# A change to a kernel

A Trainium2 kernel in raw Bass. Each change is traced through the code before it is run; then its result is given, and at the end why.

## The inputs

From the reference program:

~~~python
kernel_name = 'mk_gnn_ffn_d2_gnn_r32_4585e9'
~~~

The reference program's inputs, by name, type and shape:

~~~text
x: float32 [3125, 256]
src: int32 [50000]
dst: int32 [50000]
edge_weight: float32 [50000]
L0_gnn_weight: float32 [256, 256]
L0_gnn_bias: float32 [256]
L0_ffn_sW1: float32 [256, 256]
L0_ffn_sb1: float32 [256]
L0_ffn_sW2: float32 [256, 128]
L0_ffn_sb2: float32 [128]
L0_ffn_sW3: float32 [128, 256]
L0_ffn_sb3: float32 [256]
L0_ffn_eW1: float32 [4, 256, 128]
L0_ffn_eb1: float32 [4, 128]
L0_ffn_eW2: float32 [4, 128, 64]
L0_ffn_eb2: float32 [4, 64]
L0_ffn_eW3: float32 [4, 64, 256]
L0_ffn_eb3: float32 [4, 256]
L0_ffn_gW: float32 [256, 4]
L0_ffn_gb: float32 [4]
L1_gnn_weight: float32 [4, 256, 64]
L1_gnn_att_src: float32 [1, 4, 64]
L1_gnn_att_dst: float32 [1, 4, 64]
L1_gnn_bias: float32 [256]
L1_ffn_router_w: float32 [32, 256]
L1_ffn_router_b: float32 [32]
L1_ffn_W1: float32 [32, 256, 64]
L1_ffn_b1: float32 [32, 64]
L1_ffn_W2: float32 [32, 64, 256]
L1_ffn_b2: float32 [32, 256]
~~~

## The kernel

This version passes the check below. Parts that the changes do not touch are left out, as marked.

~~~python
from contextlib import ExitStack
import concourse.bass as bass
from concourse import mybir
ALU = mybir.AluOpType
ACT = mybir.ActivationFunctionType
AX = mybir.AxisListType
F32 = mybir.dt.float32
BF16 = mybir.dt.bfloat16
I32 = mybir.dt.int32
LEVEL = 99
D = 256
NB = 25
BN = 125
N = NB * BN
EP = 125
EC = 400
E = EP * EC
SUB = 4
G = 128 * SUB
LOG_G = G.bit_length() - 1
IPH = 2
T = SUB * IPH
NI = -(-((E + NB * (G - 1)) // G) // (2 * IPH)) * 2 * IPH
PACK = 32
NH = NI // IPH
SC = 8
NSC = EC // SC
H = 4
C1 = 65
S0 = 257
SP = 258
S1 = H * C1 + H
SA = H * C1
CH = 5
# ... lines 35 to 41 stand in the diff
BALL = 1.0 - 1e-5
CLIP = 0.99999988079071044921875
BIG = 2.0 ** 100
SERIES_BELOW = 0.04
START = {"rank_free": 3, "hot_n_ready": 1, "ad_copied": 1, "xT_act": 1,
# ... lines 47 to 50 left out
class Count:
    def __init__(self, start=0):
        self.start, self.base, self.n = start, start, 0
    def next(self, k=1):
        self.n += k
        return self.base + self.n
# ... lines 57 to 63 left out
TURNS0 = (NH - 4) // 3
def edge_steps(engine, body, *counts):
    body(0, 0, lambda k: k // 3, NH - 1)
# ... lines 67 to 73 left out
    for n in range(1 + 3 * TURNS0, NH):
        body(n, n % 3, lambda k, n=n: (n + k) // 3, NH - 1 - n)
def unpacked(engine, pair):
    return [engine.snap(v).with_bounds(min_val=0, max_val=NB - 1) for v in (pair % PACK, pair // PACK)]
def gnn_moe_kernel(nc, x, src, dst, edge_weight, g0_w, g0_b, sW1, sb1, sW2, sb2, sW3, sb3, eW1, eb1, eW2, eb2,
# ... lines 79 to 84 left out
    with ctx:
# ... lines 86 to 94 left out
        acc_all = sb("acc_all", [128, NB * SA])
        tmp_all = sb("tmp_all", [128, NB * D])
        acc, tmp = acc_all[0:BN, :], tmp_all[0:BN, :]
        acc3 = acc.rearrange("p (b f) -> p b f", f=SA)
# ... lines 99 to 105 left out
        iota_row = sb("iota_row", [128, BN])
        ident = sb("ident", [128, 128])
        ident_b = sb("ident_b", [128, 128], BF16)
        before = sb("before", [EP, EP], BF16)
# ... lines 110 to 113 left out
        pad = sb("pad", [128, SUB, 4])
# ... lines 115 to 124 left out
        item_base = [sb(f"item_base{i}", [128, NI]) for i in range(2)]
        item_pair = [sb(f"item_pair{i}", [128, NH], I32) for i in range(2)]
# ... lines 127 to 139 left out
        work = sb("work", [128, WORK])
        at = [0]
        def cut(n, parts=128, dt=F32):
            v = work[0:parts, at[0]:at[0] + n]
            at[0] += n
            assert at[0] <= WORK, at[0]
            return v if dt is F32 else v.bitcast(dt)
# ... lines 147 to 151 left out
        ge = ge.rearrange("p (h t) -> p h t", t=EC)
        hot = acc[0:EP, 0:NB * EC // 2].bitcast(BF16)
        hot3 = hot.rearrange("p (h t) -> p h t", t=EC)
        at[0] = 0
# ... lines 156 to 161 stand in the diff
        es = [cut(T) for _ in range(16)]
        nd = [cut(T) for _ in range(3)]
        gram = [cut(T) for _ in range(3)]
        at[0] = 0
        far1 = [cut(T * S1).rearrange("p (j f) -> p j f", f=S1) for _ in range(3)]
        hot_e = [cut(T * BN).rearrange("p (j n) -> p j n", n=BN) for _ in range(3)]
        hot_n = [cut(T * 64, BN, BF16) for _ in range(3)]
        pen = [pay[0][:, :, :].rearrange("p t w -> p (t w)")[0:BN, i * T * 64:(i + 1) * T * 64].bitcast(BF16)
               for i in range(3)]
        ebuf = [cut(T * 2) for _ in range(3)]
        local1 = [cut(T) for _ in range(3)]
        ad = [cut(T * H).rearrange("p (j h) -> p j h", h=H) for _ in range(4)]
# ... lines 174 to 176 left out
        tile_max = [cut(T * H, BN).rearrange("p (j h) -> p j h", h=H) for _ in range(3)]
        half_max = [cut(IPH * H, BN).rearrange("p (k h) -> p k h", h=H) for _ in range(6)]
        mn_rest = [cut(IPH * H, BN).rearrange("p (k h) -> p k h", h=H) for _ in range(2)]
        keep = [cut(IPH * H, BN).rearrange("p (k h) -> p k h", h=H) for _ in range(3)]
        a_parts = cut(NB * H * 3 // 2, BN, BF16)
        a_rest = cut(NB * H, BN)
        node_e = cut(IPH * H * 3, BN, BF16).rearrange("p (k h s) -> p k h s", h=2 * H, s=3)
# ... lines 184 to 188 left out
        route = [cut(CH * 32, BN).rearrange("p (b e) -> p b e", e=32) for _ in range(6)]
        r1 = [cut(CH, BN) for _ in range(3)]
# ... lines 191 to 214 left out
        g1_s = sb("g1_s", [128, 2, SA + 2 * H])
        g1_b_s = sb("g1_b_s", [128, 256])
        rw_n, rw_T, rb_s = tmp_all[0:32, 0:D], sb("rw_T", [128, 2, 32]), sb("rb_s", [128, 32])
        b1_s, b2_s = sb("b1_s", [128, 16]), sb("b2_s", [32, 256])
        names = ("cleared edges_loaded x_loaded w0_loaded w1_loaded w2_loaded w3_loaded w4_loaded pads_written consts "
# ... lines 220 to 226 stand in the diff
        S = {n: sem(n) for n in names}
        block = ctx.enter_context(nc.Block())
        def wide(v, n):
            return v.unsqueeze(2).to_broadcast([v.shape[0], v.shape[1], n])
        @block.sync
        def _(sp):
            def load(to, of, signal):
                sp.dma_start(to, of, allow_slow_non_contiguous=True).then_inc(S[signal], 16)
            def row(v, parts):
                return v.unsqueeze(0).to_broadcast([parts, v.shape[0]])
            load(dst_i, dst.rearrange("(p t) -> p t", t=EC), "edges_loaded")
            load(next_i[0:EP - 1, :], dst[EC:E].rearrange("(p t) -> p t", t=EC)[:, 0:1], "edges_loaded")
            load(next_i[EP - 1:EP, :], dst[E - 1:E].unsqueeze(1), "edges_loaded")
# ... lines 240 to 245 left out
            load(buckets[0][E:E + G, :].rearrange("(p j) w -> p j w", j=SUB), pad[:, :, :], "pads_written")
            load(buckets[1][E:E + G, :].rearrange("(p j) w -> p j w", j=SUB), pad[:, :, 0:2], "pads_written")
# ... lines 248 to 257 left out
            load(sb2_s[:, :], sb2.unsqueeze(1), "w1_loaded")
# ... lines 259 to 268 left out
            def scatter_staging(which):
                wid = (4, 2)[which]
                staged, scattered = (("staged_", "scattered_"), ("staged1_", "scattered1_"))[which]
                flat = pay[which][:, :, :].rearrange("p t w -> p (t w)")
                def step(it, par):
                    sp.dma_start(stage_pos[par][:, :], pos[which][:, bass.ds((2 * it + par) * SC, SC)])\
                      .then_inc(S[f"{staged}{par}"], 16)
                    sp.dma_start(stage_pay[par][:, 0:SC * wid],
                                 flat[:, bass.ds((2 * it + par) * (SC * wid), SC * wid)])\
# ... lines 278 to 289 left out
            def item_loads(which, bufs, name, used):
                wid = (4, 2)[which]
                bucketed(which)
                sem_name, per = used
                def load_slot(n, slot, free=None):
                    firsts = [sp.value_load(item_first[which][0:1, bass.ds(n * IPH + k, 1)], min_val=0, max_val=E)
                              for k in range(IPH)]
                    if free is not None:
                        sp.wait_ge(S[sem_name], free * per)
                    for k in range(IPH):
                        sp.dma_start(bufs[slot][:, k * SUB * wid:(k + 1) * SUB * wid],
                                     buckets[which][bass.ds(firsts[k], G), :].rearrange("(p j) w -> p (j w)", j=SUB))\
                          .then_inc(S[f"{name}_{slot}"], 16)
                for n in range(3):
                    load_slot(n, n)
                with sp.Fori(1, NH // 3) as it:
                    for slot in range(3):
                        load_slot(it * 3 + slot, slot, it * 3 + slot - 2)
                for n in range(NH // 3 * 3, NH):
                    load_slot(n, n % 3, n - 2)
# ... lines 310 to 322 left out
            if LEVEL >= 2:
                sp.wait_ge(S["items_ready"], 2)
                item_loads(0, ebuf0, "ebuf0", ("coef_ready", 1))
            if LEVEL >= 4:
                sp.wait_ge(S["pos_ready"], 2)
# ... lines 328 to 334 stand in the diff
                    load(W1_s[:, k, :].rearrange("p (e h) -> p e h", h=64),
                         W1[:, 128 * k:128 * k + 128, :].rearrange("e p h -> p e h"), "w4_loaded")
                sp.wait_ge(S["tmp_free"], 1)
                load(W2_s[:, :, :], W2.rearrange("e h o -> (e h) o").rearrange("(m p) o -> p m o", p=128), "w4_loaded")
# ... lines 339 to 347 left out
        def _(pool):
# ... lines 349 to 360 left out
            pool.iota(iota_row[:, :], [[1, BN]], base=0, channel_multiplier=0, allow_small_or_imprecise_dtypes=True)
# ... lines 362 to 381 left out
            def scatter(which):
                wid = (4, 2)[which]
                staged, scattered = (("staged_", "scattered_"), ("staged1_", "scattered1_"))[which]
                with pool.Fori(0, NSC // 2) as it:
                    for par in range(2):
                        pool.wait_ge(S[f"{staged}{par}"], it * 32 + 32)
                        take_wait()
                        for c in range(SC):
                            pool.indirect_dma_start(
                                out=buckets[which], out_offset=bass.IndirectOffsetOnAxis(ap=stage_pos[par][:, c:c + 1], axis=0),
                                in_=stage_pay[par][:, c * wid:(c + 1) * wid], in_offset=None)\
                                .then_inc(S[f"{scattered}{par}"], 16)
            def gather(which, table, width, bufs, to, names, sums_base):
                wid = (4, 2)[which]
                pool.wait_ge(S[f"table{which}_written"], 16)
                def slot_rows(slot, landed, free=None):
                    pool.wait_ge(S[f"{names[0]}_{slot}"], landed)
                    if free is not None:
                        pool.wait_ge(S["sum_mm"], free + sums_base)
                    take_wait()
                    for j in range(T):
                        pool.indirect_dma_start(
                            out=to[slot][:, j, 0:width], out_offset=None, in_=table,
                            in_offset=bass.IndirectOffsetOnAxis(ap=bufs[slot].bitcast(I32)[:, j * wid:j * wid + 1], axis=0))\
                            .then_inc(S[f"{names[1]}_{slot}"], 16)
                for n in range(3):
                    slot_rows(n, 16 * IPH)
                with pool.Fori(1, NH // 3) as it:
                    for slot in range(3):
                        slot_rows(slot, it * (16 * IPH) + 16 * IPH, (it * 3 + slot - 2) * 2)
                for n in range(NH // 3 * 3, NH):
                    slot_rows(n % 3, 16 * IPH * (n // 3 + 1), (n - 2) * 2)
# ... lines 414 to 417 left out
            if LEVEL >= 2:
                gather(0, table0, S0, ebuf0, far0, ("ebuf0", "got0"), 0)
            if LEVEL >= 4:
                scatter(1)
            if LEVEL >= 6:
                gather(1, table1, S1, ebuf, far1, ("ebuf", "got"), 2 * NH)
        @block.tensor
        def _(pe):
# ... lines 426 to 437 left out
            def ranks(which):
                pe.wait_ge(S["hot_ready"], which + 1)
                with pe.Fori(0, NB // CH) as i:
                    for c in range(CH):
                        a, b = bank[2 * (c % 4)], bank[2 * (c % 4) + 1]
                        pe.wait_ge(S["rank_free"], i * CH + c + which * NB + (3 if c == 0 else 0))
                        r = hot[:, bass.ds((i * CH + c) * EC, EC)]
                        pe.matmul(a[:, 0:EC], ones_b[:, :], r, start=True, stop=True)
                        pe.matmul(b[0:EP, 0:EC], before[:, :], r, start=True, stop=True).then_inc(S["rank_mm"], 1)
            def turn0(n, slot):
                pe.wait_ge(S["hot_e_ready"], n + 1)
                pe.wait_ge(S["hot_n_ready"], n + 1)
                for j in range(T):
                    mm = pe.transpose(bank[0][:, :].bitcast(BF16)[0:BN, j * 128:(j + 1) * 128], hot_e0[slot][:, j, :],
                                      ident_b[:, :])
                mm.then_inc(S["turned"], 1)
            def turn(n, par):
                pe.wait_ge(S["hot_e_ready"], n + 1 + NH)
                pe.wait_ge(S["hot_n_ready"], n + 1 + NH)
                for j in range(T):
# ... lines 458 to 464 stand in the diff
                    mm = pe.matmul(bank[6 + k][0:BN, 0:SA], hot_e[slot][:, j, :], far1[slot][:, j, 0:SA],
                                   start=(jj == 0), stop=(jj == SUB - 1))
                mm.then_inc(S["sum_mm"], 1)
            def item_regs(which, n):
                return unpacked(pe, pe.value_load(item_pair[which][0:1, bass.ds(n, 1)], min_val=0, max_val=PACK * NB - PACK + NB - 1))
            def near_rows(n, slot, tiles, first=False):
                blocks = item_regs(0, n)
                if tiles[0] == 0:
                    pe.wait_ge(S["hot_n_ready"], n + 1 + 1)
                for j in tiles:
                    if j == 0 and not first:
                        pe.wait_ge(S["dot_read"], n * T)
                    elif j >= 5:
                        pe.wait_ge(S["dot_read"], n * T + (j - 4))
                    for q in range(3):
                        mm = pe.matmul(bank[1 + j % 5][:, 0:S0], hot_n0[slot][:, j * 128:(j + 1) * 128],
                                       parts0[q][:, bass.ds(blocks[j // SUB] * SP, S0)], start=(q == 0), stop=(q == 2))
                    mm.then_inc(S["dot_mm"], 1)
            FIRST_ROWS, LAST_ROWS = range(5), range(5, T)
            def edges0(n, slot, lap, left):
                if left >= 2:
                    turn0(n + 2, (slot + 2) % 3)
                if left >= 1:
                    near_rows(n + 1, (slot + 1) % 3, LAST_ROWS)
                if left >= 2:
                    near_rows(n + 2, (slot + 2) % 3, FIRST_ROWS)
                for k in range(IPH):
                    pe.wait_ge(S["hot_w_ready"], n * 2 + k + 1)
                    for jj in range(SUB):
                        j = k * SUB + jj
                        mm = pe.matmul(bank[6 + k][0:BN, 0:S0], hot_w[:, j, :], far0[slot][:, j, 0:S0],
                                       start=(jj == 0), stop=(jj == SUB - 1))
                    mm.then_inc(S["sum_mm"], 1)
            def own_scores(n, par):
                pe.wait_ge(S["top_ready"], n + 1)
                for j in range(T):
                    mm = pe.matmul(bank[3][:, j * 6 * H:(j + 1) * 6 * H], hot_n[par][:, j * 128:(j + 1) * 128],
                                   node_e[:, j // SUB, :, :].rearrange("p h s -> p (h s)"), start=(j == 0), stop=(j == T - 1), skip_group_check=True)
# ... lines 503 to 664 left out
            if LEVEL >= 5:
                pe.wait_ge(S["w_turn"], 2)
                with pe.Fori(0, NC) as i:
                    project(i, 2 * NC, 9 * NC + NC * CH, g1_s, SA + 2 * H)
            if LEVEL >= 6:
# ... lines 670 to 675 left out
                for k in range(IPH):
                    sums1(NH - 1, (NH - 1) % 3, k)
            if LEVEL >= 7:
                pe.wait_ge(S["w4_loaded"], 48)
                with pe.Fori(0, NC) as i:
                    experts1(i)
# ... lines 682 to 692 stand in the diff
            copy(g0_T[:, :, :].rearrange("p k n -> p (k n)"), bank[0][:, :])
            act.wait_ge(S["w_turned"], 2)
            copy(rw_T[:, :, :].rearrange("p k n -> p (k n)"), bank[1][:, 0:64]).then_inc(S["w_turn"], 1)
            serve(lambda: act.activation(tmp3, X, ACT.Square))
# ... lines 697 to 702 stand in the diff
            def hot_copies(n, par):
                act.wait_ge(S["turned"], n + 1 + NH)
                for q in range(2):
                    last = copy(hot_n[par][:, q * 512:(q + 1) * 512], bank[q][0:BN, :])
                last.then_inc(S["hot_n_ready"], 1)
                for q in range(2):
                    last = act.activation(pen[par][:, q * 512:(q + 1) * 512], bank[q][0:BN, :], ACT.Copy, scale=BIG, bias=-BIG)
                last.then_inc(S["pen_ready"], 1)
            def near_norms(n, slot, tiles):
                for j in tiles:
                    act.wait_ge(S["dot_mm"], n * T + (j + 1))
# ... lines 714 to 719 stand in the diff
                serve(lambda: act.activation(es[15], es[14], ACT.Ln))
                if left >= 2:
# ... lines 722 to 731 stand in the diff
                copy(adT, bank[2][:, :].bitcast(BF16)[0:3 * H, :]).then_inc(S["ad_copied"], 1)
            def xT_copies(i, base):
                act.wait_ge(S["stage_turned"], i + 1 + base + 1)
                for p, (b0, nb) in enumerate(PARTS):
                    last = copy(xT[:, 0, b0 * BN:(b0 + nb) * BN], bank[p][:, 0:nb * BN])
                last.then_inc(S["xT_act"], 1)
            def relus(i, base, per, which, n, to, bias):
                act.wait_ge(S["mm_act"], base + i * per + which + 1)
                act.activation(to, bank[4 + which % 2][:, 0:n], ACT.Relu, bias=bias).then_inc(S["read_act"], 1)
            def experts0(i):
                xT_copies(i, NC)
                serve(lambda: act.activation(route[3][:, :, 0:4], route[3][:, :, 0:4], ACT.Exp))
                serve(lambda: act.activation(route[5][:, :, 0:4], route[5][:, :, 0:4], ACT.Exp))
# ... lines 745 to 753 left out
            def experts1(i):
                xT_copies(i, 3 * NC)
                for p, (b0, nb) in enumerate(PARTS):
                    n = nb * BN
                    for m in range(16):
                        g = p * 16 + m
                        before_p = 2 * NC * CH + 9 * NC
                        if g >= 2:
# ... lines 762 to 769 stand in the diff
                edge_steps(act, edges0, (asked, 3))
            if LEVEL >= 3:
                serve(lambda: act.activation(tmp3, X, ACT.Square))
                serve(lambda: act.activation(sc[5][:, :], sc[5][:, :], ACT.Tanh))
                serve(lambda: act.activation(tmp3, X, ACT.Square))
                with act.Fori(0, NC) as i:
                    xT_copies(i, 0)
                serve(lambda: act.activation(tmp3, X, ACT.Square))
                serve(lambda: act.activation(sc[11][:, :], sc[11][:, :], ACT.Ln))
                serve(lambda: act.activation(sc[6][:, :], sc[6][:, :], ACT.Tanh))
                serve(lambda: act.activation(tmp3, X, ACT.Square))
                serve(lambda: act.activation(tmp3, X, ACT.Square))
                serve(lambda: act.activation(sc[11][:, :], sc[11][:, :], ACT.Ln))
                serve(lambda: act.activation(sc[6][:, :], sc[6][:, :], ACT.Tanh))
            if LEVEL >= 4:
                with act.Fori(0, NC) as i:
                    asked.enter(i, 2)
                    experts0(i)
                asked.leave(NC, 2)
            if LEVEL >= 5:
                with act.Fori(0, NC) as i:
                    xT_copies(i, 2 * NC)
# ... lines 792 to 799 stand in the diff
                with act.Fori(0, NC) as i:
                    experts1(i)
        @block.vector
        def _(dve):
            own, asked = Count(), Count()
            def do(ins, meanwhile=None):
                ins.then_inc(S["dve_step"], 1)
                count = own.next()
                if meanwhile:
                    meanwhile()
                dve.wait_ge(S["dve_step"], count)
            def ask(ins):
                ins.then_inc(S["ask"], 1)
                dve.wait_ge(S["answer"], asked.next())
# ... lines 814 to 816 left out
            def root(to, v, t, beside=None, meanwhile=None):
                for i in range(11):
# ... lines 819 to 822 left out
                    elif i % 3 == 2:
                        ins = dve.reciprocal(t, to)
# ... lines 825 to 848 left out
            def bucket(which):
                do(tt(ge, key[which].unsqueeze(1).to_broadcast([EP, NB + 1, EC]),
                      bounds[0:EP, :].unsqueeze(2).to_broadcast([EP, NB + 1, EC]), ALU.is_ge))
                tt(hot3, ge[:, 0:NB, :], ge[:, 1:NB + 1, :], ALU.subtract).then_inc(S["hot_ready"], 1)
# ... lines 853 to 886 left out
                do(tt(step[:, 0:NB - 1], base[:, 1:NB], base[:, 0:NB - 1], ALU.subtract))
                do(tt(item_ge, item_no[:, :].unsqueeze(2).to_broadcast([128, NI, NB]),
                      past[:, 1:].unsqueeze(1).to_broadcast([128, NI, NB]), ALU.is_ge))
                total(item_base[which][:, :], item_ge)
                do(tt(item_ge, item_ge, step[:, 0:NB].unsqueeze(1).to_broadcast([128, NI, NB]), ALU.mult))
# ... lines 892 to 894 left out
                do(ts(item_base[which][:, :], item_base[which][:, :], float(NB - 1), None, ALU.min))
                pair = item_base[which][:, :].rearrange("p (n k) -> p n k", k=IPH)
                do(stt(item_pair[which][:, :], pair[:, :, 1], float(PACK), pair[:, :, 0], ALU.mult, ALU.add))
                ts(item_base[which][:, :], item_base[which][:, :], float(BN), None, ALU.mult).then_inc(S["items_ready"], 1)
# ... lines 899 to 903 left out
            def norm_stats():
                with dve.Fori(0, NC) as i:
                    for b in range(CH):
                        last = dve.bn_stats(stats[:, bass.ds(i * (CH * 6) + b * 6, 6)], x_flat[:, bass.ds(i * (CH * D) + b * D, D)])
                    last.then_inc(S["stats_ready"], 1)
# ... lines 909 to 913 left out
                do(tt(sc[2][:, :], st[:, :, 1], st[:, :, 4], ALU.subtract))
# ... lines 915 to 919 left out
                do(dve.reciprocal(sc[4][:, :], sc[2][:, :]))
            def normed_rows(to, i):
                for b in range(CH):
                    last = ts(to(b), x_flat[:, bass.ds(i * (CH * D) + b * D, D)], sc[0][:, bass.ds(i * CH + b, 1)],
                              sc[4][:, bass.ds(i * CH + b, 1)], ALU.add, ALU.mult)
                return last
# ... lines 926 to 928 left out
            with dve.Fori(0, NC) as i:
                normed_rows(lambda b: rows_flat[:, bass.ds(i * (CH * S1) + b * S1, D)], i).then_inc(S["rows_ready"], 1)
            dve.wait_ge(S["rows_ready"], NC)
            ask(dve.memset(marks[:, 15:16], 0.0))
# ... lines 933 to 936 left out
            do(dve.tensor_tensor_reduce(out=junk_b[:, :], in0=ball[:, :], in1=ball[:, :], scale=1.0, scalar=0.0,
                                        op0=ALU.mult, op1=ALU.add, accum_out=ball2[:, 0:1]))
            do(ts(ball2[:, 0:1], ball2[:, 0:1], MIN_NORM ** 2, None, ALU.max))
            root(ball2[:, 1:2], ball2[:, 0:1], ball2[:, 2:3])
            ask(ts(ball2[:, 1:2], ball2[:, 1:2], MIN_NORM, None, ALU.max))
            do(dve.reciprocal(ball2[:, 2:3], ball2[:, 1:2]))
            do(tt(ball2[:, 3:4], ball2[:, 3:4], ball2[:, 2:3], ALU.mult))
# ... lines 944 to 964 stand in the diff
                if j == 0:
                    dve.wait_ge(S[f"got0_{slot}"], landed)
                dve.wait_ge(S["nd_read"], n * T + (j + 1))
                near = bank[1 + j % 5][:, 0:D]
                dve.tensor_tensor_reduce(out=near, in0=far0[slot][:, j, 0:D], in1=near, scale=1.0, scalar=0.0,
                                         op0=ALU.mult, op1=ALU.add, accum_out=gram[slot][:, j:j + 1])\
                    .then_inc(S["dot_read"], 1)
# ... lines 972 to 979 stand in the diff
                def add_before(k):
                    return (lambda: add_sums0(n - 1, k, blocks[k])) if left != NH - 1 else None
                dve.wait_ge(S["dot_read"], (n + 1) * T)
                t1, a, b, den, s2, u, v, p, sn, q, big, ser, near, far_w = es[0:14]
                a_over = t1
                ts(t1, g, -2.0, 1.0, ALU.mult, ALU.add)
# ... lines 986 to 996 stand in the diff
                tt(p, b, far_n, ALU.mult)
                do(tt(v, b, g, ALU.mult))
                tt(p, p, b, ALU.mult)
                do(stt(u, v, -2.0, u, ALU.mult, ALU.add))
# ... lines 1001 to 1023 left out
                do(dve.reciprocal(q, q))
                tt(es[14], u, q, ALU.mult).then_inc(S["ask"], 1)
                do(dve.reciprocal(sn, sn))
                do(tt(far_w, far_w, sn, ALU.mult))
                tt(p, p, den, ALU.mult)
                do(tt(far_w, far_w, den, ALU.mult))
                dve.wait_ge(S["answer"], asked.next())
                do(tt(v, es[15], far_w, ALU.mult))
                do(tt(v, v, p, ALU.add))
                for k in range(IPH):
                    c = slice(k * SUB, (k + 1) * SUB)
                    tt(hot_w[:, c, :], hot_e0[slot][:, c, :], wide(v[:, c], BN), ALU.mult).then_inc(S["hot_w_ready"], 1)
            def add_sums0(n, k, b):
                dve.wait_ge(S["sum_mm"], n * 2 + (k + 1))
                dve.wait_ge(S["sum_read"], n * 2 + (k + 1) + 1)
                to = rows_flat[:, bass.ds(b * S1, S0)]
                tt(to, to, bank[6 + k][0:BN, 0:S0], ALU.add).then_inc(S["sum_read"], 1)
            def own_tops(n, slot):
# ... lines 1042 to 1044 left out
                for k in range(IPH):
                    ts(a_v[:, k, :], a_src[:, bass.ds(blocks[k] * H, H)], 1.0, None, ALU.mult)
                    ts(node_e[:, k, 0:H, :].rearrange("p h s -> p (h s)"), a_parts[:, bass.ds(blocks[k] * (H * 3), H * 3)],
                       1.0, None, ALU.mult)
                do(dve.tensor_reduce(new, tile_max[slot].rearrange("p (k j) h -> p k h j", k=IPH), AX.X, ALU.max))
                for k in range(IPH):
                    t = top[:, bass.ds(blocks[k] * H, H)]
# ... lines 1052 to 1060 left out
                do(tt(mn_rest[0], mn, to[:, :, :, 0], ALU.subtract))
                do(ts(to[:, :, :, 1], mn_rest[0], 1.0, None, ALU.mult))
                do(tt(mn_rest[1], mn_rest[0], to[:, :, :, 1], ALU.subtract))
                ts(to[:, :, :, 2], mn_rest[1], 1.0, None, ALU.mult).then_inc(S["top_ready"], 1)
                tt(mn, mo, mn, ALU.subtract).then_inc(S["ask"], 1)
                asked.next()
            def split_ad(slot, q):
                a = far1[slot][:, :, SA:SA + H]
                if q == 0:
                    return ts(ad12[:, :, :, 0], a, 1.0, None, ALU.mult)
                if q == 1:
                    return tt(ad[0], a, ad12[:, :, :, 0], ALU.subtract)
                if q == 2:
                    return ts(ad12[:, :, :, 1], ad[0], 1.0, None, ALU.mult)
                if q == 3:
                    return tt(ad[1], ad[0], ad12[:, :, :, 1], ALU.subtract)
                return ts(ad12[:, :, :, 2], ad[1], 1.0, None, ALU.mult)
            def weigh(n, slot, lap, left):
                far, far_next = far1[slot], (slot + 1) % 3
                if left >= 1:
                    dve.wait_ge(S[f"got_{far_next}"], lap(1) * (16 * T) + 16 * T)
                    do(split_ad(far_next, 0))
                    split_ad(far_next, 1)
                dve.wait_ge(S["edge_mm"], n + 1)
                do(dve.tensor_reduce(own_s, bank[3][:, 0:T * 6 * H].rearrange("p (j e s) -> p j e s", e=2 * H, s=3),
                                     AX.X, ALU.add))
# ... lines 1087 to 1092 stand in the diff
                tt(ad[3], ad[3], own_s[:, :, H:], ALU.subtract).then_inc(S["ask"], 1)
# ... lines 1094 to 1103 stand in the diff
                    dve.tensor_reduce(tile_max[slot][:, j, :], bank[4 + j % 2][0:BN, :].rearrange("p (h e) -> p h e", h=H),
                                      AX.X, ALU.max).then_inc(S["max_read"], 1)
            def rescale(n, slot, k, b):
                dve.wait_ge(S["sum_read"], n * 2 + (k + 1 + 2 * NH) + 1)
                to = acc[:, bass.ds(b * SA, SA)].rearrange("p (h c) -> p h c", h=H)
                return tt(to, to, wide(keep[slot][:, k, :], C1), ALU.mult)
            def add_sums1(n, k, b):
                to = acc[:, bass.ds(b * SA, SA)]
                dve.wait_ge(S["sum_mm"], n * 2 + (k + 1 + 2 * NH))
                tt(to, to, bank[6 + k][0:BN, 0:SA], ALU.add).then_inc(S["sum_read"], 1)
# ... lines 1114 to 1119 stand in the diff
                for k in range(IPH):
                    def next_tops(*tiles):
                        return (lambda: tops(n + 1, next_slot, tiles)) if left >= 1 else None
                    if left < NH - 1:
                        do(rescale(n - 1, slot_before, k, before[k]), next_tops(2 * k, 2 * k + 1))
                        add_sums1(n - 1, k, before[k])
                    elif left >= 1:
# ... lines 1127 to 1134 stand in the diff
                do(dve.tensor_copy(part[0], rest))
                dve.wait_ge(S["table0_written"], 16)
                do(tt(rest, rest, part[0], ALU.subtract))
                do(dve.tensor_copy(part[1], rest))
                do(tt(rest, rest, part[1], ALU.subtract))
# ... lines 1140 to 1147 stand in the diff
                for k, b in enumerate(item_regs(0, NH - 1)):
                    add_sums0(NH - 1, k, b)
                dve.wait_ge(S["sum_read"], 2 * NH + 2)
            def per_row(to, v, by, op=ALU.mult):
                return tt(to, v, wide(by[:, :], D), op)
            def of_row(r, to, v, op=ALU.mult):
                return tt(to, v, r[0:BN, :].unsqueeze(1).to_broadcast([BN, NB, D]), op)
            def artanh(v, out, t):
# ... lines 1156 to 1158 left out
                do(dve.reciprocal(q, q))
                do(ts(p, v, 1.0, None, ALU.add))
                ask(tt(sc[11][:, :], p, q, ALU.mult))
# ... lines 1162 to 1165 left out
                do(tt(p, p, out, ALU.subtract))
# ... lines 1167 to 1169 left out
            def norm_of(to, v2, t, least=MIN_NORM):
# ... lines 1171 to 1174 left out
            def xT_copies(i, base):
                dve.wait_ge(S["stage_turned"], i + 1 + base + 1)
                for p, (b0, nb) in enumerate(PARTS):
                    last = dve.tensor_copy(xT[:, 1, b0 * BN:(b0 + nb) * BN], bank[2 + p][:, 0:nb * BN])
                last.then_inc(S["xT_dve"], 1)
            def chunk(v, i, stride, width=D):
                return v[:, bass.ds(i * (CH * stride), CH * stride)].rearrange("p (b f) -> p b f", f=stride)[:, :, 0:width]
            def stage_rows(i, base, v, by, stride):
                dve.wait_ge(S["stage_turned"], i + base + 1)
                tt(stage3, chunk(v, i, stride), by[:, bass.ds(i * CH, CH)].unsqueeze(2).to_broadcast([BN, CH, D]),
# ... lines 1185 to 1188 left out
            if LEVEL >= 3:
                n_b, a2, xa, y2, xy, th, t2, c1, c2, den, u2 = (sc[q][:, :] for q in (15, *range(1, 11)))
                t5, t6, t7 = sc[12][:, :], sc[13][:, :], sc[14][:, :]
                with dve.Fori(0, NC) as i:
                    normed_rows(lambda b: acc[:, bass.ds(i * (CH * SA) + b * SA, D)], i).then_inc(S["rows_ready"], 1)
                dve.wait_ge(S["rows_ready"], 2 * NC)
                do(tt(tmp3, X0, wide(rows[:, :, D], D), ALU.mult))
                do(ts(sc[0][:, :], n_b, -1.0, 1.0, ALU.mult, ALU.add))
                do(tt(X, X, wide(sc[0][:, :], D), ALU.mult))
                ask(tt(X, X, tmp3, ALU.add))
# ... lines 1199 to 1202 left out
                do(ts(t5, t5, MIN_NORM, None, ALU.max))
                do(dve.reciprocal(t5, t5))
# ... lines 1205 to 1255 left out
                x2, xy, c3, c4, den = sc[2][:, :], sc[3][:, :], sc[7][:, :], sc[8][:, :], sc[9][:, :]
# ... lines 1257 to 1302 left out
            def experts0(i):
# ... lines 1304 to 1327 left out
                do(dve.reciprocal(r1[1], r1[1]))
                dve.memset(route[0][:, :, 4:5], 1.0)
                tt(route[0][:, :, 0:4], w, wide(r1[1], 4), ALU.mult).then_inc(S["gates_ready"], 1)
                dve.wait_ge(S["gates_turned"], i + 1)
                for p, (b0, nb) in enumerate(PARTS):
                    last = dve.tensor_copy(gT[:, b0 * BN:(b0 + nb) * BN], bank[1 + p][0:5, 0:nb * BN])
                last.then_inc(S["gT_ready"], 1)
# ... lines 1335 to 1342 left out
            if LEVEL >= 4:
                norm_stats()
                with dve.Fori(0, NC) as i:
                    own.enter(i, STEPS_X0)
                    asked.enter(i, 2)
                    experts0(i)
                own.leave(NC, STEPS_X0)
                asked.leave(NC, 2)
                dve.wait_ge(S["read_dve"], NC * CH + 9 * NC + 1)
            if LEVEL >= 5:
                for which in range(2):
                    if which == 0:
# ... lines 1355 to 1357 left out
                        do(dve.tensor_copy(g1_s[:, :, 0:SA].rearrange("p k (h c) -> p k h c", h=H)[:, :, :, 0:64], g1_n))
                    for k in range(2):
                        do(tt(junk_b[:, :], g1_n[:, k, :, :].rearrange("p h c -> p (h c)"), g1_att[:, which, :], ALU.mult))
                        do(dve.tensor_reduce(g1_s[:, k, SA + which * H:SA + which * H + H],
# ... lines 1362 to 1365 left out
                with dve.Fori(0, NC) as i:
                    stage_normed(i, 2 * NC)
                    xT_copies(i, 2 * NC)
                    for b in range(CH):
                        dve.wait_ge(S["mm_dve"], i * CH + (b + 1 + 9 * NC + NC * CH))
                        ts(rows_flat[:, bass.ds(i * (CH * S1) + b * S1, S1)], bank[4 + b % 4][0:BN, 0:S1], 1.0, None, ALU.mult)
                        dve.tensor_copy(a_src[:, bass.ds(i * (CH * H) + b * H, H)], bank[4 + b % 4][0:BN, S1:S1 + H])\
                            .then_inc(S["read_dve"], 1)
                dve.wait_ge(S["read_dve"], 9 * NC + 2 * NC * CH + 1)
                dve.memset(rows[:, :, 0:SA].rearrange("p b (h c) -> p b h c", h=H)[:, :, :, C1 - 1], 1.0)\
# ... lines 1376 to 1378 left out
            if LEVEL >= 6:
                a_part = a_parts.rearrange("p (q s) -> p q s", s=3)
                do(ts(a_part[:, :, 0], a_src[:, :], 1.0, None, ALU.mult))
                do(tt(a_rest, a_src[:, :], a_part[:, :, 0], ALU.subtract))
# ... lines 1383 to 1390 stand in the diff
                split_ad(0, 4).then_inc(S["ad_split"], 1)
                tops(0, 0, range(T))
                edge_steps(dve, edges1, (own, 3 * STEPS1), (asked, 6))
                for k, b in enumerate(item_regs(1, NH - 1)):
                    do(rescale(NH - 1, (NH - 1) % 3, k, b))
                    add_sums1(NH - 1, k, b)
                dve.wait_ge(S["sum_read"], 4 * NH + 2)
                sums4 = acc.rearrange("p (q c) -> p q c", c=C1)
                den = a_src[:, :]
                do(ts(den, sums4[:, :, C1 - 1], 1e-16, None, ALU.max))
                do(dve.reciprocal(den, den))
                do(tt(tmp.rearrange("p (q c) -> p q c", c=64), sums4[:, :, 0:64], wide(den, 64), ALU.mult))
# ... lines 1403 to 1405 left out
            def experts1(i):
                stage_normed(i, 3 * NC)
                xT_copies(i, 3 * NC)
                hot_r, lg, eq, no, v, _ = route
                dve.wait_ge(S["logit_mm"], NC + 1 + i)
                do(tt(lg, bank[0][0:BN, 0:CH * 32].rearrange("p (b e) -> p b e", e=32),
                      rb_s[0:BN, :].unsqueeze(1).to_broadcast([BN, CH, 32]), ALU.add))
                do(dve.tensor_reduce(r1[0], lg, AX.X, ALU.max))
                do(tt(eq, lg, wide(r1[0], 32), ALU.is_equal))
                do(stt(no, iota_row[0:BN, 0:32].unsqueeze(1).to_broadcast([BN, CH, 32]), -32.0, eq, ALU.add, ALU.mult))
                do(dve.tensor_reduce(r1[1], no, AX.X, ALU.min))
                do(tt(hot_r, no, wide(r1[1], 32), ALU.is_equal))
                tt(hot_r, hot_r, eq, ALU.mult).then_inc(S["gates_ready"], 1)
                dve.wait_ge(S["gates_turned"], NC + 1 + i)
                for p, (b0, nb) in enumerate(PARTS):
                    dve.tensor_copy(rT[:, b0 * BN:(b0 + nb) * BN], bank[1 + p][0:32, 0:nb * BN])
                    last = dve.tensor_copy(rTb[:, b0 * BN:(b0 + nb) * BN], bank[1 + p][0:32, 0:nb * BN])
                last.then_inc(S["gT_ready"], 1)
                before_p = 2 * NC * CH + 9 * NC
                for p, (b0, nb) in enumerate(PARTS):
# ... lines 1426 to 1431 left out
                    for b in range(nb):
                        k = (0, 19)[p] + 16 + b
                        dve.wait_ge(S["mm_dve"], before_p + 1 + i * 37 + k)
                        to = x_flat[:, bass.ds((i * CH + b0 + b) * D, D)]
                        stt(to, bank[6 + k % 2][0:BN, 0:D], 0.0, to, ALU.max, ALU.add).then_inc(S["read_dve"], 1)
            if LEVEL >= 7:
                norm_stats()
                dve.memset(marks[:, 15:16], 0.0).then_inc(S["tmp_free"], 1)
                with dve.Fori(0, NC) as i:
                    own.enter(i, STEPS_X1)
                    experts1(i)
                own.leave(NC, STEPS_X1)
# ... lines 1444 to 1464 left out
~~~

## The check

Each version is built for the chip and then run in the instruction-level simulator with its race detector on. The run must end, and the outputs must be finite and agree with the reference within bounds. A version can fail by a data race, a semaphore race, a deadlock, NaN or inf, wrong values, a read of memory that it has not written, or a refusal by the build. The simulator fills memory that was never written with NaN and refuses most reads of bytes that still belong to an earlier tile.

## Change 1, to the kernel above

~~~diff
--- before.py
+++ after.py
@@ -35,7 +35,7 @@
 CT = CH * BN
 NC = NB // CH
 W1_LOADS = 20
-STEPS0, STEPS1, STEPS_X0, STEPS_X1 = 30, 18, 25, 6
+STEPS0, STEPS1, STEPS_X0, STEPS_X1 = 29, 17, 25, 6
 PARTS = ((0, 3), (3, 2))
 EPS = 1e-5
 MIN_NORM = 1e-15
@@ -156,6 +156,7 @@
         far0 = [cut(T * SP).rearrange("p (j f) -> p j f", f=SP) for _ in range(3)]
         hot_w = cut(T * BN).rearrange("p (j n) -> p j n", n=BN)
         hot_e0 = [cut(T * BN // 2, 128, BF16).rearrange("p (j n) -> p j n", n=BN) for _ in range(3)]
+        distance0 = cut(T * BN).rearrange("p (j n) -> p j n", n=BN)
         hot_n0 = [cut(T * 64, BN, BF16) for _ in range(3)]
         ebuf0 = [cut(T * 4) for _ in range(3)]
         local0 = [cut(T) for _ in range(3)]
@@ -220,7 +221,7 @@
                  "dve_step keys_ready hot_ready rank_mm rank_free pos_ready items_ready staged_0 staged_1 "
                  "staged1_0 staged1_1 scattered_0 scattered_1 scattered1_0 scattered1_1 "
                  "misplaced_ready misplaced_mm order_known placed ask answer table0_ready table0_written parts_ready stats_ready rows_ready table1_ready table1_written "
-                 "ebuf0_0 ebuf0_1 ebuf0_2 got0_0 got0_1 got0_2 ebuf_0 ebuf_1 ebuf_2 got_0 got_1 got_2 hot_w_ready hot_e_ready turned hot_n_ready dot_mm nd_read dot_read "
+                 "ebuf0_0 ebuf0_1 ebuf0_2 got0_0 got0_1 got0_2 ebuf_0 ebuf_1 ebuf_2 got_0 got_1 got_2 hot_w_ready local_ready abs_ready msg_act hot_e_ready turned hot_n_ready dot_mm nd_read dot_read "
                  "coef_ready sum_mm sum_read ad_split ad_turned ad_copied pen_ready max_mm "
                  "max_read top_ready edge_mm msg_ready w_turn w_turned stage_ready stage_turned xT_act xT_dve "
                  "dense_left acc_free tmp_free mm_act read_act mm_dve read_dve logit_mm gates_ready gates_turned gT_ready out_ready out_stored").split()
@@ -328,7 +329,7 @@
                 scatter_staging(1)
             if LEVEL >= 6:
                 sp.wait_ge(S["dense_left"], 1)
-                item_loads(1, ebuf, "ebuf", ("msg_ready", IPH))
+                item_loads(1, ebuf, "ebuf", ("msg_ready", 1))
             if LEVEL >= 7:
                 sp.wait_ge(S["acc_free"], 1)
                 for k in range(2):
@@ -458,7 +459,7 @@
                     mm = pe.transpose(bank[j // 4][0:BN, (j % 4) * 128:(j % 4) * 128 + 128], hot_e[par][:, j, :], ident[:, :])
                 mm.then_inc(S["turned"], 1)
             def sums1(n, slot, k):
-                pe.wait_ge(S["msg_ready"], n * 2 + k + 1)
+                pe.wait_ge(S[("msg_ready", "msg_act")[k]], n + 1)
                 pe.wait_ge(S["sum_read"], n * 2 + k + 2 * NH + 1)
                 for jj in range(SUB):
                     j = k * SUB + jj
@@ -682,11 +683,11 @@
         @block.scalar
         def _(act):
             asked = Count()
-            def serve(*calls):
-                act.wait_ge(S["ask"], asked.next())
-                for c in calls[:-1]:
-                    c()
-                calls[-1]().then_inc(S["answer"], 1)
+            def serve(call):
+                count = asked.next()
+                act.wait_ge(S["ask"], count)
+                call().then_inc(S["answer"], 1)
+                return count
             def copy(to, of):
                 return act.activation(to, of, ACT.Copy)
             act.wait_ge(S["w_turned"], 1)
@@ -697,6 +698,15 @@
             act.wait_ge(S["table0_ready"], 1)
             act.dma_start(table0.rearrange("(b p) f -> p b f", p=BN), rows[:, :, 0:S0]).then_inc(S["table0_written"], 16)
             serve(lambda: act.activation(ball2[:, 3:4], ball2[:, 1:2], ACT.Tanh))
+            def own_nodes(which, n, slot):
+                local, hot = ((local0, hot_e0), (local1, hot_e))[which]
+                distance = (distance0, hot_e[slot])[which]
+                act.wait_ge(S["local_ready"], n + 1 + which * NH)
+                for j in range(T):
+                    last = act.activation(distance[:, j, :], iota_row[:, :], ACT.Abs, bias=local[slot][:, j:j + 1])
+                last.then_inc(S["abs_ready"], 1)
+                act.wait_ge(S["abs_ready"], n + 1 + which * NH)
+                act.activation(hot[slot], distance, ACT.Relu, scale=-1.0, bias=1.0).then_inc(S["hot_e_ready"], 1)
             def hot_copies0(n, slot):
                 act.wait_ge(S["turned"], n + 1)
                 copy(hot_n0[slot], bank[0][:, :].bitcast(BF16)[0:BN, :]).then_inc(S["hot_n_ready"], 1)
@@ -714,6 +724,10 @@
                     copy(nd[slot][:, j:j + 1], bank[1 + j % 5][:, D:D + 1]).then_inc(S["nd_read"], 1)
             def edges0(n, slot, lap, left):
                 if left >= 2:
+                    if left < NH - 1:
+                        act.wait_ge(S["hot_w_ready"], n * 2)
+                    act.wait_ge(S["hot_e_ready"], n + 2)
+                    own_nodes(0, n + 2, (slot + 2) % 3)
                     hot_copies0(n + 2, (slot + 2) % 3)
                 if left >= 1:
                     near_norms(n + 1, (slot + 1) % 3, range(5, T))
@@ -722,10 +736,19 @@
                     near_norms(n + 2, (slot + 2) % 3, range(5))
             def edges1(n, slot, lap, left):
                 serve(lambda: act.activation(keep[slot], half_max[5], ACT.Exp))
-                serve(lambda: act.activation(ad[3], ad[3], ACT.Exp))
+                answered = serve(lambda: act.activation(ad[3], ad[3], ACT.Exp))
                 if left >= 1:
                     ad_copy(n + 1)
+                act.wait_ge(S["answer"], answered)
+                for j in range(SUB, T):
+                    for h in range(H):
+                        part = far1[slot][:, j, h * C1:(h + 1) * C1]
+                        last = act.activation(part, part, ACT.Copy, scale=ad[3][:, j, h:h + 1])
+                last.then_inc(S["msg_act"], 1)
                 if left >= 2:
+                    if left < NH - 1:
+                        act.wait_ge(S["sum_mm"], n * 2 + 2 * NH)
+                    own_nodes(1, n + 2, (slot + 2) % 3)
                     hot_copies(n + 2, (slot + 2) % 3)
             def ad_copy(n):
                 act.wait_ge(S["ad_turned"], n + 1)
@@ -762,8 +785,11 @@
                             act.wait_ge(S["read_dve"], before_p + i * 37 + (g - 1 if g < 18 else g + 2) + 1)
                         relus(i, 18 * NC, 32, g, n, hid[:, m % 2, 0:n], b1_s[:, m:m + 1])
             if LEVEL >= 2:
+                own_nodes(0, 0, 0)
                 hot_copies0(0, 0)
                 near_norms(0, 0, range(5))
+                act.wait_ge(S["hot_e_ready"], 1)
+                own_nodes(0, 1, 1)
                 hot_copies0(1, 1)
                 near_norms(0, 0, range(5, T))
                 near_norms(1, 1, range(5))
@@ -792,8 +818,10 @@
                 act.wait_ge(S["table1_ready"], 1)
                 act.dma_start(table1.rearrange("(b p) f -> p b f", p=BN), rows[:, :, :]).then_inc(S["table1_written"], 16)
             if LEVEL >= 6:
+                own_nodes(1, 0, 0)
                 hot_copies(0, 0)
                 ad_copy(0)
+                own_nodes(1, 1, 1)
                 hot_copies(1, 1)
                 edge_steps(act, edges1, (asked, 6))
             if LEVEL >= 7:
@@ -944,21 +972,13 @@
             do(ts(ball[:, :], ball[:, :], ball2[:, 3:4], None, ALU.mult))
             do(dve.tensor_tensor_reduce(out=junk_b[:, :], in0=ball[:, :], in1=ball[:, :], scale=1.0, scalar=0.0,
                                         op0=ALU.mult, op1=ALU.add, accum_out=ball2[:, 4:5]))
-            PIECES = 4
-            def own_nodes(which, n, slot, lap, piece=None):
-                wid, name, buf, local, hot = ((4, "ebuf0", ebuf0, local0, hot_e0), (2, "ebuf", ebuf, local1, hot_e))[which]
-                buf, local, hot = buf[slot], local[slot], hot[slot]
-                if piece is None or piece == 0:
-                    dve.wait_ge(S[f"{name}_{slot}"], lap * (16 * IPH) + 16 * IPH)
-                    do(tt(local.rearrange("p (k j) -> p k j", k=IPH),
-                          buf.rearrange("p (k j w) -> p k j w", k=IPH, w=wid)[:, :, :, 1],
-                          item_base[which][:, bass.ds(n * IPH, IPH)].unsqueeze(2).to_broadcast([128, IPH, SUB]), ALU.subtract))
-                for q in (range(PIECES) if piece is None else [piece]):
-                    c = slice(q * (T // PIECES), (q + 1) * (T // PIECES))
-                    last = tt(hot[:, c, :], iota_row[:, :].unsqueeze(1).to_broadcast([128, T // PIECES, BN]),
-                              wide(local[:, c], BN), ALU.is_equal)
-                    if q == PIECES - 1:
-                        last.then_inc(S["hot_e_ready"], 1)
+            def local_nodes(which, n, slot, lap):
+                wid, name, buf, local = ((4, "ebuf0", ebuf0, local0), (2, "ebuf", ebuf, local1))[which]
+                dve.wait_ge(S[f"{name}_{slot}"], lap * (16 * IPH) + 16 * IPH)
+                tt(local[slot].rearrange("p (k j) -> p k j", k=IPH),
+                   item_base[which][:, bass.ds(n * IPH, IPH)].unsqueeze(2).to_broadcast([128, IPH, SUB]),
+                   buf[slot].rearrange("p (k j w) -> p k j w", k=IPH, w=wid)[:, :, :, 1], ALU.subtract)\
+                    .then_inc(S["local_ready"], 1)
             def item_regs(which, n):
                 return unpacked(dve, dve.value_load(item_pair[which][0:1, bass.ds(n, 1)], min_val=0, max_val=PACK * NB - PACK + NB - 1))
             def dot(n, slot, landed, j):
@@ -972,8 +992,8 @@
             def edges0(n, slot, lap, left):
                 g, own_n, far_n = gram[slot], nd[slot], far0[slot][:, :, D]
                 w = ebuf0[slot].rearrange("p (j w) -> p j w", w=4)[:, :, 2]
-                def nodes(piece):
-                    return (lambda: own_nodes(0, n + 2, (slot + 2) % 3, lap(2), piece)) if left >= 2 else None
+                if left >= 2:
+                    local_nodes(0, n + 2, (slot + 2) % 3, lap(2))
                 def next_dot(j):
                     if left >= 1 and j < T:
                         dot(n + 1, (slot + 1) % 3, lap(1) * (16 * T) + 16 * T, j)
@@ -986,11 +1006,11 @@
                 ts(b, own_n, -1.0, 1.0, ALU.mult, ALU.add)
                 do(tt(den, own_n, far_n, ALU.mult))
                 tt(a, t1, far_n, ALU.add)
-                do(tt(den, den, t1, ALU.add), nodes(0))
-                do(ts(den, den, MIN_NORM, None, ALU.max), nodes(1))
-                do(dve.reciprocal(den, den), nodes(2))
+                do(tt(den, den, t1, ALU.add))
+                do(ts(den, den, MIN_NORM, None, ALU.max))
+                do(dve.reciprocal(den, den))
                 tt(a_over, a, den, ALU.mult)
-                do(tt(b, b, den, ALU.mult), nodes(3))
+                do(tt(b, b, den, ALU.mult))
                 if left != NH - 1:
                     blocks = item_regs(0, n - 1)
                 tt(u, a_over, own_n, ALU.mult)
@@ -1087,6 +1107,8 @@
                 if left >= 1:
                     split_ad(far_next, 2)
                 do(tt(ad[2], far[:, :, SA:SA + H], own_s[:, :, 0:H], ALU.add))
+                if left < NH - 1:
+                    dve.wait_ge(S["msg_act"], n)
                 if left >= 1:
                     split_ad(far_next, 3)
                 do(stt(ad[3], ad[2], 0.2, ad[2], ALU.mult, ALU.max))
@@ -1094,10 +1116,9 @@
                 if left >= 1:
                     split_ad(far_next, 4).then_inc(S["ad_split"], 1)
                 dve.wait_ge(S["answer"], asked.next())
-                for k in range(IPH):
-                    rows_k = far[:, k * SUB:(k + 1) * SUB, 0:SA].rearrange("p j (h c) -> p j h c", h=H)
-                    tt(rows_k, rows_k, ad[3][:, k * SUB:(k + 1) * SUB, :].unsqueeze(3).to_broadcast([128, SUB, H, C1]),
-                       ALU.mult).then_inc(S["msg_ready"], 1)
+                rows_0 = far[:, 0:SUB, 0:SA].rearrange("p j (h c) -> p j h c", h=H)
+                tt(rows_0, rows_0, ad[3][:, 0:SUB, :].unsqueeze(3).to_broadcast([128, SUB, H, C1]), ALU.mult)\
+                    .then_inc(S["msg_ready"], 1)
             def tops(n, slot, tiles):
                 for j in tiles:
                     dve.wait_ge(S["max_mm"], n * T + (j + 1))
@@ -1114,6 +1135,8 @@
             def edges1(n, slot, lap, left):
                 if left < NH - 1:
                     before = item_regs(1, n - 1)
+                if left >= 2:
+                    local_nodes(1, n + 2, (slot + 2) % 3, lap(2))
                 own_tops(n, slot)
                 weigh(n, slot, lap, left)
                 next_slot, slot_before = (slot + 1) % 3, (slot + 2) % 3
@@ -1127,8 +1150,6 @@
                         tops(n + 1, next_slot, (2 * k, 2 * k + 1))
                 if left >= 1:
                     tops(n + 1, next_slot, range(4, T))
-                if left >= 2:
-                    own_nodes(1, n + 2, slot_before, lap(2))
             if LEVEL >= 2:
                 part = [v.rearrange("p (b f) -> p b f", f=SP)[:, :, 0:S0] for v in parts0]
                 rest = rows[:, :, 0:S0]
@@ -1140,8 +1161,8 @@
                 do(dve.tensor_copy(part[2], rest))
                 dve.memset(rest, 0.0).then_inc(S["parts_ready"], 1)
                 dve.wait_ge(S["parts_ready"], 1)
-                own_nodes(0, 0, 0, 0)
-                own_nodes(0, 1, 1, 0)
+                local_nodes(0, 0, 0, 0)
+                local_nodes(0, 1, 1, 0)
                 for j in range(T):
                     dot(0, 0, 16 * T, j)
                 edge_steps(dve, edges0, (own, 3 * STEPS0), (asked, 3))
@@ -1383,8 +1404,8 @@
                 do(ts(a_part[:, :, 1], a_rest, 1.0, None, ALU.mult))
                 do(tt(a_rest, a_rest, a_part[:, :, 1], ALU.subtract))
                 do(ts(a_part[:, :, 2], a_rest, 1.0, None, ALU.mult))
-                own_nodes(1, 0, 0, 0)
-                own_nodes(1, 1, 1, 0)
+                local_nodes(1, 0, 0, 0)
+                local_nodes(1, 1, 1, 0)
                 dve.wait_ge(S["got_0"], 16 * T)
                 for q in range(4):
                     do(split_ad(0, q))
~~~

### Trace

1. Hunks in order.
- STEPS0 30→29, STEPS1 18→17.
- A new cut `distance0`, T*BN fp32, which moves hot_n0, ebuf0, local0, es, nd and gram upward in `work`.
- Three semaphores: local_ready, abs_ready, msg_act.
- SP's ebuf release becomes ("msg_ready", 1).
- `sums1` waits msg_ready for k=0 and msg_act for k=1, at n+1.
- `serve` takes one call and returns its count.
- ACT `own_nodes` (Abs, then Relu) replaces the DVE is_equal; ACT edges0 and edges1 call it.
- ACT also scales the second half of far1.
- ACT prologues for both phases.
- DVE `local_nodes` writes local0/local1; the `nodes` pieces go.
- DVE waits msg_act before rewriting ad[3], and its message multiply covers only j 0..3.
- DVE prologues use `local_nodes`.

2. Step counts. The old `own_nodes` held exactly one `do` (the local subtract); its is_equal pieces held none. `local_nodes` has no `do`. Each steady body thus loses one dve_step: 30→29 and 18→17. The edge_steps arguments are 3*STEPS0 and 3*STEPS1, so both agree. Asks stay at one per edges0 and two per edges1.

3. Space. T=8, NI=124, NH=62. Phase one in fp32 words: far0 3·8·258=6192, hot_w 1000, hot_e0 1500, distance0 1000, hot_n0 1536, ebuf0 96, local0 24, es 128, nd 24, gram 24. That totals 11524 words, 46096 bytes. WORK's value is left out, but the second layout gives a lower bound: far1 3·8·264=6336, hot_e 3000, hot_n 1536, ebuf 48, local1 24, ad 128, tile_max 96, half_max 48, mn_rest 16, keep 24, a_parts 150, a_rest 100, node_e 24. This is 11530 before lines 174–176. The old kernel passed `assert at[0] <= WORK`, so WORK ≥ 11530 and 11524 fits. What the bucket layout keeps at words 10524–11524 is in omitted lines; the phase-one users come after items_ready and the DVE's own bucket work.

4. Does the value match? local = item_base − node, where node is dst in phase one and src in phase two, and Abs computes |iota + local| = |iota − (node − base)|. Relu(1 − d) gives 1 at d=0 and 0 for every integer d≥1, so it is exact in bf16 and fp32. A pad edge that formerly matched nothing has |d|≥1 and gives 0.

5. Operands. Abs takes `[128,1]` fp32 bias `local[slot][:, j:j+1]`, from SBUF to SBUF. Relu takes scale −1.0 and an immediate bias 1.0; the Trainium skill allows scale and bias as immediates or pointers. It also places relu and abs in every table set, so Ln and Exp need no switch. How the builder holds a constant 1.0 is not visible. The in-place far1 scaling uses a `[128,1]` scale from ad[3]. `local_nodes` has both SBUF inputs starting at partition 0.

6. Is distance0 safe inside ACT? Abs to Relu: all T Abs precede `last.then_inc(abs_ready)` and `wait_ge(abs_ready, n+1+which*NH)`. Relu of n+1 to the Abs of n+2: edges0 waits `hot_e_ready, n + 2`, meaning items 0..n+1. In the prologue `hot_e_ready, 1` stands before item 1. Phase two works in place in hot_e[slot], a different buffer for each neighbouring item, so no further wait is needed.

7. hot_e0 reuse. Item n+2 takes the slot of n−1. Its readers are PE turn0(n−1), which ACT saw through `turned`, and DVE's hot_w multiply, two increments per item. At n=1 ACT waits hot_w_ready 2 (item 0), at n=30 it waits 60, and at the last n=59 it waits 118. n=0 writes slot 2, never used in this phase. DVE's read of hot_e0 follows nd_read, which ACT raises after `hot_copies0`, itself after PE saw hot_e_ready.

8. local0/local1 reuse. DVE edges0(n) overwrites the slot of item n−1. DVE has passed nd_read for n−1, raised by ACT after its abs_ready wait on n−1. In phase two, the answers of edges1(n−1) come after own_nodes(1, n−1), which ran in ACT edges1(n−3). Both are ordered. ACT's iota_row read comes behind local_ready, so behind DVE's earlier view of the constants.

9. Deadlock in edges0? ACT edges0(n) waits hot_w_ready 2n, the end of DVE edges0(n−1). That DVE body needs nd_read of item n, from ACT edges0(n−2) and (n−1), and the Ln answer of ACT edges0(n−1). Neither lies past the new wait. DVE's early wait for ebuf0 of n+2 needs coef_ready n, given in edges0(n−1). Thus no cycle. Prologue: ACT runs own_nodes(0,1) after near_norms(0, range(5)). If PE turned item 1 before its first rows of item 0, that would hang. PE's prologue is left out; steady PE order (turn0, LAST_ROWS, FIRST_ROWS) matches ACT's copy/norm order, which suggests turn0(0), rows(0), turn0(1).

10. msg_ready and far1. msg_ready now rises once per item. SP's load of n waits n−2, so the DVE has weighed its part of items 0..n−3. PE k=0 reads far1 j 0..3 after msg_ready n+1; k=1 reads j 4..7 after msg_act n+1. The last ACT multiply carries the increment and ACT finishes in order. ACT's reads of far1 follow `ask`, which DVE raised after waiting got. The gather into the slot waits sum_mm for n−3, and that matmul waited msg_act.

11. ad[3]. ACT's Exp writes it, and ACT then waits `answer >= answered` before using it as a scale; the Trainium skill warns of this kind of stale operand, and the wait covers it. DVE rewrites ad[3] for n in the stt after `msg_act >= n`, so items 0..n−1 have been scaled. n=0 has no earlier reader.

12. hot_e reuse and edges1 liveness. ACT waits sum_mm 2n+2NH, i.e. all sums of items 0..n−1, before writing the slot of n−1. n=1: 126 with NH=62, which is 124 plus item 0's two. DVE formerly made hot_e(n+2) after add_sums1(n−1) and after all tops(n+1). PE must therefore already issue those before turn(n+2), and ACT's new point asks for no more. sums1(n−1, 1) needs msg_act n from ACT edges1(n−1), already past. DVE's msg_act n is likewise past.

13. Phase boundary: ACT's first own_nodes(1,0,0) waits local_ready NH+1=63. Phase one gives 62 (two in the prologue, n+2 for n=0..59), so the 63rd is DVE's, issued after its read_dve wait that closes the dense stage.

14. Forecast: a pass. The riskiest new access is ACT's in-place scaling of far1 with ad[3], closed by `act.wait_ge(S["answer"], answered)` and DVE's `msg_act` wait. Residual doubt rests on PE's unseen prologue (a hang), the words newly occupied in `work`, and the constant bias.

Verdict before the run: it passes the check (chance of passing: 80 in 100).

### Result

The version passed the check.

## Why change 1 passed

A near version failed with a data race:

~~~text
RaceCondition: Single-core race (core 0)
READ(work) without proper synchronization with prior op WRITE(work) which is Activation instruction #1353, but this READ is only synchronized with Activation instructions through #1347.
Prior Instruction I-4674 : ACT Activation wait:S[ask]>=86 out=[dt.float32@work_set+11040:[[13060, 128], [1, 32]]] in=[dt.float32@work_set+11040:[[13060, 128], [1, 32]], 0, 1, 0] func=ActivationFunctionType.Exp  update:S[answer]++1
[cut]
~~~

From that version to this one:

~~~diff
--- before.py
+++ after.py
@@ -684,9 +684,9 @@
         def _(act):
             asked = Count()
-            def serve(*calls):
-                act.wait_ge(S["ask"], asked.next())
-                for c in calls[:-1]:
-                    c()
-                calls[-1]().then_inc(S["answer"], 1)
+            def serve(call):
+                count = asked.next()
+                act.wait_ge(S["ask"], count)
+                call().then_inc(S["answer"], 1)
+                return count
             def copy(to, of):
                 return act.activation(to, of, ACT.Copy)
@@ -737,7 +737,8 @@
             def edges1(n, slot, lap, left):
                 serve(lambda: act.activation(keep[slot], half_max[5], ACT.Exp))
-                serve(lambda: act.activation(ad[3], ad[3], ACT.Exp))
+                answered = serve(lambda: act.activation(ad[3], ad[3], ACT.Exp))
                 if left >= 1:
                     ad_copy(n + 1)
+                act.wait_ge(S["answer"], answered)
                 for j in range(SUB, T):
                     for h in range(H):
~~~

The place most easily broken is the scalar engine reading its own fresh result. In `edges1` it writes `ad[3]` with `Exp` and then uses `scale=ad[3][:, j, h:h + 1]` for tiles 4 to 7. Coming later on one queue does not make that read safe. The Trainium skill's Vector engine page reports it measured: a per-partition operand that the op just before wrote is read stale without a semaphore, a ScalarE accumulator output used as the next op's `scale` included.

The line that holds it is `act.wait_ge(S["answer"], answered)`. `serve` now returns its count, and the `Exp` itself raises `answer` on completion, so the wait ends only when `ad[3]` is written.

The near version lacks that wait. Its message names the prior write: an ACT `Exp` in place, output equal to input, 32 words per partition, the size of `ad[3]` (T*H = 32), updating `S[answer]`. The unsynchronised READ of `work` is cut from the message; likely it is the first scaling activation. It was synchronised only through Activation instruction #1347, short of #1353.

The other direction, the vector engine rewriting `ad[3]` for the next item, is held by `dve.wait_ge(S["msg_act"], n)`. No printed run removes that wait.

On a chip. No chip run of this version is shown, and a pass in the simulator leaves that open.

The trace in hindsight. The forecast was right. Step 11 decided it: it named the stale scale operand and the `answer >= answered` wait, which the near version's race confirms. Recounted: 11524 words for the first layout, 11530 for the second before the omitted cuts, 126 for `sum_mm` at n=1, and 63 for the first phase-two `local_ready`. Step 9's order of the tensor engine's prologue rested on left-out lines, as did the words newly used in `work`, and the constant bias on how the builder holds it; the pass settles all three for the simulator.

To carry over. When an engine starts using a result it has just written as a per-partition scale, look for a wait that covers that write's completion, or an explicit drain, between the two; queue order alone is not enough.
